# A change to a kernel

A Trainium2 kernel in raw Bass. Each change is traced through the code before it is run; then its result is given, and at the end why.

## The inputs

From the reference program:

~~~python
kernel_name = 'mk_lm_tower_d1_tok_ids512_r4_312ec1'
~~~

The reference program's inputs, by name, type and shape:

~~~text
x: int32 [128, 128]
L0_tok_pos_table: float32 [512, 128]
L0_tok_nest_table: float32 [16, 128]
L0_tok_seg_table: float32 [8, 128]
L0_tok_W: float32 [384, 128]
L0_attn_wq: float32 [128, 8, 64]
L0_attn_bq: float32 [8, 64]
L0_attn_wk: float32 [128, 8, 64]
L0_attn_bk: float32 [8, 64]
L0_attn_wv: float32 [128, 8, 64]
L0_attn_bv: float32 [8, 64]
L0_attn_wo: float32 [8, 64, 128]
L0_attn_bo: float32 [128]
L0_ffn_router_w: float32 [8, 128]
L0_ffn_router_b: float32 [8]
L0_ffn_fc1_w: float32 [8, 512, 128]
L0_ffn_fc1_b: float32 [8, 512]
L0_ffn_fc2_w: float32 [8, 128, 256]
L0_ffn_fc2_b: float32 [8, 128]
~~~

## The kernel

This version passes the check below. Parts that the changes do not touch are left out, as marked.

~~~python
import numpy as np
import concourse.bass as bass
from concourse import mybir
from concourse.alu_op_type import AluOpType as ALU
from contextlib import ExitStack
S = 128
D = 128
HEADS, HD = 8, 64
PAIRS = HEADS // 2
NEST, SEG = 16, 8
PARTS = 3
CODES = PARTS * (NEST + SEG)
EXPERTS, HID = 8, 256
FC1 = 2 * HID
# ... lines 15 to 21 stand in the diff
WBUFS = 4
NEG_INF = -10000000000.0
HUGE = 3.0e38
EPS = 1e-5
LEAD = 64
SW_LEAD = 16
def octet_steps(previous):
    steps = []
# ... lines 30 to 32 left out
    for k in range(OB):
# ... lines 34 to 63 left out
        elif n == 2:
            steps.append(("norm", half + 2))
            late("scatter", g - 1, 2, 5)
        elif n == 3:
# ... lines 68 to 73 stand in the diff
    return [(st[0], st[1] + (OB if st[0] in ("project", "probsT", "mix", "scale1") else 2), *st[2:])
            for st in octet_steps(True) if st[1] < 0]
# ... lines 76 to 78 left out
def build(nc, a, out, codes_dram, xs, pads, spare, nseq):
    F32, F32R, BF16, I32 = mybir.dt.float32, mybir.dt.float32r, mybir.dt.bfloat16, mybir.dt.int32
# ... lines 81 to 83 left out
    octets = nseq // OB
    U32 = mybir.dt.uint32
    NT = nseq * S
# ... lines 87 to 93 stand in the diff
        def sb(name, shape, dt=F32):
            return ctx.enter_context(nc.sbuf_tensor(name, shape, dt))
        def sem(name):
            return ctx.enter_context(nc.semaphore(name))
        led = []
        def led_sem(name):
            s = sem(name)
# ... lines 101 to 128 left out
        kT = [sb(f"kT{i}", [128, PAIRS, GB * S]) for i in range(2)]
        v = [sb(f"v{i}", [S, GB, HEADS * HD]) for i in range(2)]
        taken = [0, 0]
        def scratch(room, parts, cols, dt=F32):
# ... lines 133 to 144 left out
        masked = [sb(f"masked{i}", [S, HEADS, S]) for i in range(2)]
        neg_max = [sb(f"neg_max{i}", [S, HEADS]) for i in range(2)]
        probs = [sb(f"probs{i}", [S, HEADS, S]) for i in range(2)]
# ... lines 148 to 151 left out
        h2 = [sb(f"h2_{i}", [S, GB, D]) for i in range(2)]
# ... lines 153 to 156 left out
        region = sb("region", [S, TOPK, EXPERTS])
# ... lines 158 to 160 left out
        normed2 = [sb(f"normed2_{i}", [S, GB, ROW]) for i in range(2)]
# ... lines 162 to 164 left out
        gap = sb("gap", [S, GB]); gap_exp = sb("gap_exp", [S, GB]); gap_one = sb("gap_one", [S, GB])
        ranks = sb("ranks", [S, 2, TOPK, GB, EXPERTS]); filled = sb("filled", [S, GB + 1, TOPK, EXPERTS])
        rows_f = sb("rows_f", [S, TOPK, GB, EXPERTS]); rows_2 = sb("rows_2", [S, TOPK, GB, EXPERTS]); row_f = sb("row_f", [S, TOPK, GB])
        row = [sb(f"row{i}", [S, TOPK, GB], I32) for i in range(2)]
        ends = sb("ends", [1, LISTS], I32)
        block_no = sb("block_no", [1, PH]); tiles_f = sb("tiles_f", [1, LISTS]); tiles_i = sb("tiles_i", [1, LISTS], I32)
# ... lines 171 to 177 stand in the diff
        is_hi = sb("is_hi", [2, 1])
# ... lines 179 to 189 stand in the diff
        ps = ctx.enter_context(nc.psum_tensor("ps", [128, 8, 512], F32))
        SCORES, PROBST, MIX, QUERY, KEY, VALUE = 0, 2, 4, 5, 6, 7
        s_const = sem("s_const"); s_x = sem("s_x"); s_w = sem("s_w"); s_wqkv = sem("s_wqkv"); s_codes = sem("s_codes")
        s_codes_out = sem("s_codes_out"); s_pads = sem("s_pads"); s_pads_out = sem("s_pads_out"); s_pool = sem("s_pool"); s_dve = sem("s_dve"); s_table_ps = sem("s_table_ps")
        s_table = sem("s_table"); s_whi = sem("s_whi"); s_wlo = sem("s_wlo"); s_bias_v = sem("s_bias_v"); s_bias_o_ps = sem("s_bias_o_ps"); s_bias_o = sem("s_bias_o")
# ... lines 195 to 206 left out
        h2_stored = [led_sem("h2_stored0"), led_sem("h2_stored1")]
        var_ready = led_sem("var_ready"); var2_ready = led_sem("var2_ready"); rstd_ready = led_sem("rstd_ready"); rstd2_ready = led_sem("rstd2_ready")
        bn_done = led_sem("bn_done")
        p_own = sem("p_own")
# ... lines 211 to 216 left out
        gap_one_ready = led_sem("gap_one_ready"); weight0_ready = led_sem("weight0_ready"); weight1_ready = led_sem("weight1_ready")
        ranks_full = led_sem("ranks_full"); ranks_ready = led_sem("ranks_ready")
        filled_step = led_sem("filled_step"); rows_a = led_sem("rows_a"); rows_b = led_sem("rows_b"); rows_c = led_sem("rows_c")
        row_ready = led_sem("row_ready"); filled_next = led_sem("filled_next"); token_ready = led_sem("token_ready")
        scattered = [sem("scattered0"), sem("scattered1")]
        filled_start = led_sem("filled_start"); ends_ready = led_sem("ends_ready"); padded = led_sem("padded")
        table_own = led_sem("table_own"); table_ready = led_sem("table_ready")
        xt_in = [led_sem(f"xt_in{i}") for i in range(XBUFS)]
        w1_in = [led_sem(f"w1_in{i}") for i in range(WBUFS)]
        x3T_full = led_sem("x3T_full"); x3hi_ready = led_sem("x3hi_ready"); x3lo_ready = led_sem("x3lo_ready")
        h1_full = led_sem("h1_full"); h2_full = led_sem("h2_full"); gate_ready = led_sem("gate_ready"); actT_ready = led_sem("actT_ready")
# ... lines 228 to 237 stand in the diff
        @block.sync
        def _(sp):
            for s in led:
                sp.sem_inc(s, LEAD)
# ... lines 242 to 251 left out
            sp.dma_start(bias_o[:], a["bo"].broadcast_to([128, D])).then_inc(s_wqkv, 16)
            sp.dma_start(w_o[:], a["wo"].rearrange("(c p) n -> p c n", c=PAIRS)).then_inc(s_wqkv, 16)
            sp.dma_start(w1_raw[0][:].rearrange("p a b -> p (a b)"), a["w1"][:, 0:EXPERTS * FC1 // 2]).then_inc(s_w1, 16)
            sp.dma_start(w1_raw[1][:].rearrange("p a b -> p (a b)"), a["w1"][:, EXPERTS * FC1 // 2:]).then_inc(s_w1, 16)
            sp.dma_start(w2[:], a["w2"]).then_inc(s_w1, 16)
# ... lines 257 to 262 stand in the diff
            sp.dma_start(cd[nseq:nseq + OB], codes_sb[0:OB]).then_inc(s_codes_out, 16)
            sp.wait_ge(s_codes_out, 32)
            def load_codes(G, par):
# ... lines 266 to 331 stand in the diff
            def link(ins):
                own[0] += 1
                ins.then_inc(p_own, 1)
                pool.wait_ge(p_own, own[0])
            link(pool.memset(ident[:], 0.0))
            link(pool.affine_select(out=ident[:], in_=ident[:], compare_op=ALU.not_equal, fill=1.0, base=0,
                                    pattern=[[-1, 128]], channel_multiplier=1))
            link(pool.memset(causal[:], HUGE))
            link(pool.affine_select(out=causal[:], in_=causal[:], compare_op=ALU.is_ge, fill=NEG_INF, base=0,
                                    pattern=[[-1, 128]], channel_multiplier=1))
            link(pool.memset(ones[:], 1.0))
            link(pool.memset(earlier[:], 1.0))
            link(pool.affine_select(out=earlier[:], in_=earlier[:], compare_op=ALU.is_gt, fill=0.0, base=0,
# ... lines 345 to 358 stand in the diff
            pool.iota(small[:, 0:1], pattern=[[0, 1]], base=0, channel_multiplier=1,
                      allow_small_or_imprecise_dtypes=True).then_inc(s_const, 1)
            def step(o, st):
                kind, i = st[0], st[1]
                if kind == "embed":
# ... lines 364 to 366 left out
                    carry_wait(pool)
                    pool.tensor_scalar(var_eps[:], moments[:, :, 1], EPS, None, ALU.add).then_inc(var_ready, 1)
                    pool.wait_ge(var_ready, LEAD + G + 1)
                    pool.tensor_tensor(rstd[:], var_eps[:], minus_half[:], ALU.pow).then_inc(rstd_ready, 1)
                elif kind == "route_norm":
# ... lines 372 to 374 left out
                    carry_wait(pool)
                    pool.tensor_scalar(var_eps2[:], moments2[:, :, 1], EPS, None, ALU.add).then_inc(var2_ready, 1)
                    pool.wait_ge(var2_ready, LEAD + G + 1)
                    pool.tensor_tensor(rstd2[:], var_eps2[:], minus_half[:], ALU.pow).then_inc(rstd2_ready, 1)
# ... lines 379 to 386 stand in the diff
                    carry_wait(pool)
                    pool.tensor_tensor(probs[par][:, 0:4], probs[par][:, 0:4], inv_sums[par][:, 0:4].unsqueeze(2).broadcast_to([S, 4, S]),
                                       ALU.mult).then_inc(scaled0, 1)
                elif kind == "residual":
# ... lines 391 to 393 left out
                    pool.tensor_tensor(residual[i % 2][:], h[i % 2][:], bias_o[:].unsqueeze(1).broadcast_to([S, GB, D]),
                                       ALU.add).then_inc(residual_ready, 1)
                elif kind == "route_ranks":
                    G = 2 * o + i
                    pool.wait_ge(ranks_ready, LEAD + G + 1)
                    for j in range(GB):
                        pool.tensor_tensor(filled[:, j + 1], filled[:, j], ranks[:, 1, :, j], ALU.add).then_inc(filled_step, 1)
                        pool.wait_ge(filled_step, LEAD + GB * G + j + 1)
                    pool.tensor_tensor(rows_f[:], ranks[:, 0], filled[:, 0:GB].rearrange("p j k e -> p k j e"), ALU.add).then_inc(rows_c, 1)
                    pool.wait_ge(rows_c, LEAD + G + 1)
                    pool.wait_ge(rows_b, LEAD + G)
                    carry_wait(pool)
                    pool.tensor_tensor(rows_2[:], rows_f[:], chosen[:], ALU.mult).then_inc(rows_a, 1)
                    pool.tensor_copy(filled[:, 0], filled[:, GB]).then_inc(filled_next, 1)
                elif kind == "scatter":
                    G, par = 2 * o + i, i % 2
                    pool.wait_ge(row_ready, LEAD + G + 1)
# ... lines 411 to 428 stand in the diff
            pool.wait_ge(filled_start, LEAD + 1)
# ... lines 430 to 433 left out
            with pool.Fori(1, octets) as o:
                for st in octet_steps(True):
                    step(o, st)
            steps = last_steps()
            n = steps.index(("route_ranks", 1)) + 1
            for st in steps[:n]:
                step(octets - 1, st)
            pool.wait_ge(filled_next, LEAD + 2 * octets)
# ... lines 442 to 459 stand in the diff
            act.wait_ge(s_wqkv, 16 * 8)
            nc.scalar.mul(bias_q8[:], bias_qk[:, 0], HD ** -0.5).then_inc(s_whi, 1)
            nc.scalar.copy(w_hi[:], w_raw[:]).then_inc(s_whi, 1)
            def halve(n, z):
                act.wait_ge(x3T_full, LEAD + n + 1)
                act.wait_ge(h2_full, LEAD + n - 1)
                nc.scalar.copy(x3_hi[z], ps[:, XB[z], 0:BLK]).then_inc(x3hi_ready, 1)
            def block_of(n, j, last=False):
                z = j % 2
                act.wait_ge(h1_full, LEAD + n + 1)
# ... lines 470 to 476 stand in the diff
                kind, i = st[0], st[1]
                if kind == "normT":
# ... lines 479 to 482 left out
                    nc.scalar.copy(xT_hi[par][:], ps[:, VALUE]).then_inc(xhi_ready, 1)
                elif kind in ("query", "key"):
# ... lines 485 to 489 left out
                    if kind == "query":
                        nc.scalar.activation(qT[par][:, pair], ps[:, QUERY], ACT.Identity, bias=bias_q8[:, pair:pair + 1],
                                             scale=HD ** -0.5).then_inc(qk_ready, 1)
# ... lines 493 to 514 left out
                elif kind == "probsT":
# ... lines 516 to 518 left out
                    nc.scalar.copy(probsT[:, 0:4], ps[:, PROBST]).then_inc(pTa_ready, 1)
                elif kind == "route_ranks":
                    G = 2 * o + i
                    act.wait_ge(gap_ready, LEAD + G + 1)
                    act.wait_ge(weight1_ready, LEAD + G)
                    nc.scalar.activation(gap_exp[:], gap[:], ACT.Exp).then_inc(gap_exp_ready, 1)
                elif kind == "mix":
# ... lines 526 to 528 left out
                    nc.scalar.copy(mixedT[:], ps[:, MIX]).then_inc(mixT_ready, 1)
            for st in first_steps():
                step(0, st)
            act.wait_ge(s_w1, 16 * 6)
            act.wait_ge(s_ones, 1)
# ... lines 534 to 540 stand in the diff
            with act.Fori(1, octets) as o:
                for st in octet_steps(True):
                    step(o, st)
            for st in last_steps():
                step(octets - 1, st)
            nc.scalar.activation(table_in[:], zeros[:, 0:1], ACT.Silu).then_inc(silu_in, 1)
            act.wait_ge(silu_in, LEAD + 1)
            halve(0, 0)
            with act.Fori(0, TOPK * PH // XBUFS - 1) as i:
                for j in range(XBUFS):
                    block_of(XBUFS * i + j, j)
            for j in range(XBUFS):
                block_of(TOPK * PH - XBUFS + j, j, last=(j == XBUFS - 1))
        @block.vector
        def _(dve):
            own = [0]
            def link(ins):
                own[0] += 1
                ins.then_inc(s_dve, 1)
                dve.wait_ge(s_dve, own[0])
# ... lines 561 to 577 left out
            V.tensor_scalar(codes_sb[:, 0], down[:], 0.0, float(NEST - 1), ALU.max, ALU.min).then_inc(s_codes, 1)
# ... lines 579 to 612 left out
            def step(o, st):
# ... lines 614 to 695 left out
                elif kind == "route_logits":
# ... lines 697 to 708 left out
                    carry_wait(dve)
# ... lines 710 to 712 left out
                elif kind == "route_choose":
                    dve.wait_ge(gap_exp_ready, LEAD + G)
                    V.tensor_tensor(gap[:], top[:, :, 1], top[:, :, 0], ALU.subtract).then_inc(gap_ready, 1)
# ... lines 716 to 721 left out
                    for k in range(2):
                        V.tensor_tensor(chosen[:, k], expert_no[:].unsqueeze(1).broadcast_to([S, GB, EXPERTS]),
                                        top_no[:, :, k:k + 1].broadcast_to([S, GB, EXPERTS]), ALU.is_equal).then_inc(chosen_ready, 1)
                elif kind == "route_weight":
# ... lines 726 to 734 stand in the diff
                    V.tensor_copy(ranks[:], ps[:, KEY, 0:2 * TOPK * GB * EXPERTS].rearrange("p (a k j e) -> p a k j e", a=2, k=TOPK, j=GB)).then_inc(ranks_ready, 1)
                elif kind == "route_rows":
                    dve.wait_ge(rows_a, LEAD + G + 1)
                    dve.wait_ge(row_ready, LEAD + G)
# ... lines 739 to 745 stand in the diff
                dve.wait_ge(ends_ready, LEAD + 1)
                n = [0]
                def link(ins):
                    n[0] += 1
                    ins.then_inc(table_own, 1)
                    dve.wait_ge(table_own, LEAD + n[0])
# ... lines 752 to 756 left out
                for k in range(TOPK):
                    es = slice(k * EXPERTS, (k + 1) * EXPERTS)
                    link(V.tensor_tensor_scan(tiles_end[:, es], tiles_f[:, es], tab_zero[:], 0.0, ALU.add, ALU.add))
                    link(V.tensor_tensor(passed[:], block_no[:].unsqueeze(2).broadcast_to([1, PH, EXPERTS]),
                                         tiles_end[:, es].unsqueeze(1).broadcast_to([1, PH, EXPERTS]), ALU.is_ge))
                    link(V.tensor_reduce(tab_e[:, k], passed[:], AX, ALU.add))
# ... lines 763 to 769 stand in the diff
                                       ALU.mult, ALU.add).then_inc(table_ready, 1)
            def rest(n, z):
                dve.wait_ge(x3hi_ready, LEAD + n + 1)
                V.tensor_tensor(x3_lo[z], ps[:, XB[z], 0:BLK], x3_hi[z].bitcast(F32), ALU.subtract).then_inc(x3lo_ready, 1)
# ... lines 774 to 788 stand in the diff
            for st in first_steps():
                step(0, st)
            dve.wait_ge(s_bhi, 2)
            link(V.tensor_scalar(is_hi[:], small[0:2, 0:1], 0.0, None, ALU.is_equal))
            link(V.tensor_tensor(b2_raw[:], b2_raw[:], b2_hi[:].bitcast(F32), ALU.subtract))
            link(V.tensor_scalar(b2_raw[:], b2_raw[:], small[0:2, 0:1], None, ALU.mult))
            V.scalar_tensor_tensor(b2_parts[:], b2_hi[:].bitcast(F32), is_hi[:], b2_raw[:], ALU.mult, ALU.add).then_inc(s_blo, 1)
# ... lines 796 to 802 stand in the diff
                for st in octet_steps(True):
                    step(o, st)
            for st in last_steps():
                step(octets - 1, st)
            make_table()
            rest(0, 0)
            turns = PH // XBUFS
            for k in range(TOPK):
                for j in range(XBUFS):
                    block_of(XBUFS * k * turns + j, j)
                    if j > 0:
                        give(k, k * turns, j - 1)
                    elif k > 0:
                        give(k - 1, k * turns - 1, XBUFS - 1)
                with dve.Fori(k * turns + 1, (k + 1) * turns - (k == TOPK - 1)) as i:
                    for j in range(XBUFS):
                        block_of(XBUFS * i + j, j)
                        if j > 0:
                            give(k, i, j - 1)
                        else:
                            give(k, i - 1, XBUFS - 1)
            i = TOPK * turns - 1
            for j in range(XBUFS):
                block_of(XBUFS * i + j, j, last=(j == XBUFS - 1))
                if j > 0:
                    give(TOPK - 1, i, j - 1)
                else:
                    give(TOPK - 1, i - 1, XBUFS - 1)
            give(TOPK - 1, i, XBUFS - 1)
        @block.tensor
        def _(pe):
            T = nc.tensor
            pe.wait_ge(s_w, 16 * 4)
# ... lines 836 to 846 left out
            def three(dst, w_hi_, w_lo_, x_hi_, x_lo_):
                T.matmul(dst, w_hi_, x_hi_, start=True, stop=False)
                T.matmul(dst, w_hi_, x_lo_, start=False, stop=False)
                return T.matmul(dst, w_lo_, x_hi_, start=False, stop=True)
            def step(o, st, first=False):
# ... lines 852 to 870 left out
                elif kind == "query":
# ... lines 872 to 877 left out
                    cols = slice(pair * 128, (pair + 1) * 128)
                    three(ps[:, QUERY], w_hi[:, 0, cols], w_lo[:, 0, cols], xT_hi[par][:], xT_lo[par][:]).then_inc(qk_full, 1)
                elif kind == "key":
# ... lines 881 to 888 left out
                    cols = slice(pair * 128, (pair + 1) * 128)
                    three(ps[:, KEY], w_hi[:, 1, cols], w_lo[:, 1, cols], xT_hi[par][:], xT_lo[par][:]).then_inc(qk_full, 1)
                elif kind == "value":
# ... lines 892 to 895 left out
                    cols = slice(j * S, (j + 1) * S)
                    three(ps[:, VALUE], xT_hi[par][:, cols], xT_lo[par][:, cols], w_hi[:, 2], w_lo[:, 2]).then_inc(v_full, 1)
                elif kind == "scores":
# ... lines 899 to 902 left out
                    cols = slice(j * S, (j + 1) * S)
                    for pair in range(PAIRS):
                        for e in range(2):
                            rows = slice(e * HD, (e + 1) * HD)
# ... lines 907 to 950 left out
                elif kind == "route_logits":
                    if i < 1:
                        pe.wait_ge(qk_ready, LEAD + 2 * PAIRS * (G + 2) + 8)
                    pe.wait_ge(s_w1, 16 * 6)
# ... lines 955 to 959 left out
                elif kind == "route_ranks":
                    if i < 0:
                        pe.wait_ge(qk_ready, LEAD + 2 * PAIRS * (G + 3) + 2)
                    pe.wait_ge(chosen_ready, LEAD + TOPK * (G + 1))
                    n = TOPK * GB * EXPERTS
                    T.matmul(ps[:, KEY, 0:n], earlier[:], chosen[:].rearrange("p k j e -> p (k j e)"), start=True, stop=True)
                    T.matmul(ps[:, KEY, n:2 * n], ones[:], chosen[:].rearrange("p k j e -> p (k j e)"), start=True,
# ... lines 967 to 973 stand in the diff
                ins.then_inc(x3T_full, 1)
            def fc1(i, j, side):
# ... lines 976 to 982 stand in the diff
                z = j % 2
                pe.wait_ge(actT_ready, LEAD + 2 * (n + 1))
                pe.wait_ge(y_ready, LEAD + n - 1)
                T.matmul(ps[:, YB[z], 0:BLK], ones_r[:], b2_parts[:, bass.ds(e * D, D)].unsqueeze(1).broadcast_to([2, 2, D]), start=True, stop=False)
                for half in range(2):
                    for r in range(2):
                        ins = T.matmul(ps[:, YB[z], r * D:(r + 1) * D], actT[z][:, half, r * S:(r + 1) * S],
                                       w2[:, bass.ds(e * 2 * D + half * D, D)], start=False, stop=(half == 1 and r == 1))
                ins.then_inc(fc2_full, 1)
            def block_of(i, j, first=False, last=False):
                n, z = XBUFS * i + j, j % 2
                pe.wait_ge(x3lo_ready, LEAD + n + 1)
                pe.wait_ge(w1_in[j % WBUFS], LEAD + 16 * (XBUFS // WBUFS * i + j // WBUFS + 1))
                pe.wait_ge(gate_ready, LEAD + 2 * (n - 1))
                fc1(i, j, 0)
                if not first:
                    entry = pe.value_load(table[0:1, bass.ds(n - 1, 1)], min_val=0, max_val=16 * (BLOCKS - 1) + EXPERTS - 1)
                if not last:
                    rows_in(n + 1, i + (j + 1) // XBUFS, (j + 1) % XBUFS)
                pe.wait_ge(actT_ready, LEAD + 2 * (n - 1))
                fc1(i, j, 1)
                if not first:
                    fc2(n - 1, (j - 1) % XBUFS, entry & (EXPERTS - 1))
# ... lines 1006 to 1009 left out
            with pe.Fori(1, octets) as o:
                for st in octet_steps(True):
                    step(o, st)
            for st in last_steps():
                step(octets - 1, st)
            pe.wait_ge(ranks_ready, LEAD + 2 * octets)
            pe.wait_ge(table_ready, LEAD + 1)
            pe.wait_ge(s_blo, 1)
            rows_in(0, 0, 0)
            turns = TOPK * PH // XBUFS
            for j in range(XBUFS):
                block_of(0, j, first=(j == 0))
            with pe.Fori(1, turns - 1) as i:
                for j in range(XBUFS):
                    block_of(i, j)
            for j in range(XBUFS):
                block_of(turns - 1, j, last=(j == XBUFS - 1))
            n = TOPK * PH - 1
            entry = pe.value_load(table[0:1, n:n + 1], min_val=0, max_val=16 * (BLOCKS - 1) + EXPERTS - 1)
            fc2(n, XBUFS - 1, entry & (EXPERTS - 1))
def kernel(**i):
    import concourse.bacc as bacc
    from concourse.bass_utils import run_bass_kernel_spmd as run
    nc = bacc.Bacc("TRN2", target_bir_lowering=False, num_devices=1)
    i = {k: np.asarray(v) for k, v in i.items()}
    nseq = i["x"].shape[0]
    nest, seg = i["L0_tok_nest_table"].T, i["L0_tok_seg_table"].T
    laid = {
# ... lines 1038 to 1040 left out
        "nestT": np.concatenate([nest] * PARTS + [np.zeros((128, PARTS * SEG), nest.dtype)], axis=1),
        "segT": np.concatenate([np.zeros((128, PARTS * NEST), seg.dtype)] + [seg] * PARTS, axis=1),
        "wq": i["L0_attn_wq"].reshape(D, -1), "wk": i["L0_attn_wk"].reshape(D, -1), "wv": i["L0_attn_wv"].reshape(D, -1),
        "bq": i["L0_attn_bq"].reshape(PAIRS, 128).T, "bk": i["L0_attn_bk"].reshape(PAIRS, 128).T,
        "bv": i["L0_attn_bv"].reshape(PAIRS, 128).T, "bo": i["L0_attn_bo"].reshape(1, -1),
        "wo": i["L0_attn_wo"].reshape(-1, D),
# ... lines 1047 to 1059 stand in the diff
    build(nc, a, out, codes, xs, pads, spare, nseq)
    r = run(nc, [{"in_" + k: v for k, v in laid.items()}], core_ids=[0])
    return r.results[0]["out_h"][0:tokens].reshape(nseq, S, D)
~~~

## The check

Each version is built for the chip and then run in the instruction-level simulator with its race detector on. The run must end, and the outputs must be finite and agree with the reference within bounds. A version can fail by a data race, a semaphore race, a deadlock, NaN or inf, wrong values, a read of memory that it has not written, or a refusal by the build. The simulator fills memory that was never written with NaN and refuses most reads of bytes that still belong to an earlier tile. The race detector takes semaphore waits and drains, with what follows from them, as order. Queue order serves between TensorE's matmuls and transposes, except in the row-tile case below; on another engine it does not order a compute instruction's write after an earlier compute instruction's read, whatever the distance. It also counts as data races, when nothing orders them, two engines on one PSUM bank and 32-partition quadrant, reads included; two matmuls from different row tiles of one tiling mode into one bank and quadrant; and two Pool instructions in which different Q7 cores both read or both write the same 16 partitions, the cores being counted from each operand's start partition. A wait on an engine's compute instruction covers its earlier compute instructions. Most reads of SBUF or PSUM bytes last written under another tensor's name are refused, padding included.

## Change 1, to the kernel above

~~~diff
--- before.py
+++ after.py
@@ -15,7 +15,12 @@
 GB = 4
 OB = 2 * GB
 BLK = 256
-ROW = D + 3
+PART = D + 2
+ROW = 2 * PART
+TOKEN, BASE, TARGET = D + 1, PART, ROW - 1
+WEIGHT = (ROW - 2, D)
+GOES_TO = (TARGET, TOKEN)
+W1ROW = 2 * FC1 + 4
 TOPK = 2
 LISTS = TOPK * EXPERTS
 XBUFS = 8
@@ -68,6 +73,8 @@
             steps.append(("normT", half + 2))
             steps.append(("residual", half + 1))
             late("scatter", g - 1, 5, TOPK * GB)
+        if not previous:
+            steps.extend(("pad", n) for n in ((2 * k, 2 * k + 1) if k < GB else (GB + k,)))
         steps.append(("exp", k, 1))
     return steps
 def last_steps():
@@ -87,7 +94,7 @@
     PH = NT // BLK + EXPERTS
     R = NT + BLK
     PR = EXPERTS * (R + BLK)
-    BLOCKS = TOPK * PR // BLK
+    BLOCKS = PR // BLK
     TRASH = LISTS + EXPERTS
     ctx = ExitStack()
     with ctx:
@@ -171,7 +178,8 @@
         tiles_end = sb("tiles_end", [1, LISTS]); passed = masked[0][0:1].rearrange("p a b -> p (a b)")[:, 0:PH * EXPERTS].rearrange("p (t e) -> p t e", e=EXPERTS)
         tab_zero = sb("tab_zero", [1, EXPERTS]); tab_e = sb("tab_e", [1, TOPK, PH]); tab_b = sb("tab_b", [1, TOPK, PH])
         table = sb("table", [1, TOPK * PH], I32)
-        w1_parts = sb("w1_parts", [D, EXPERTS, 2, FC1], F32R)
+        w1_parts = sb("w1_parts", [D, EXPERTS, W1ROW], F32R)
+        b1_all = sb("b1_all", [128, EXPERTS, 4])
         w1_raw = [kT[1], qT[1]]
         w2 = sb("w2", [128, EXPERTS * 2 * D])
         b2_raw = sb("b2_raw", [2, EXPERTS * D]); b2_hi = sb("b2_hi", [2, EXPERTS * D], F32R); b2_parts = sb("b2_parts", [2, EXPERTS * D], F32R)
@@ -179,11 +187,13 @@
         ones_f = sb("ones_f", [2, S]); ones_r = sb("ones_r", [2, S], F32R)
         table_in = sb("table_in", [S, 1])
         zeros = sb("zeros", [S, D])
-        w1_now = [sb(f"w1_now{i}", [D, 2, FC1], F32R) for i in range(WBUFS)]
-        b1_now = [sb(f"b1_now{i}", [128, 4]) for i in range(XBUFS)]
-        pad_rows = sb("xt", [S, XBUFS, 2, ROW])
-        xt = [pad_rows[:, i] for i in range(XBUFS)]
-        y = [probs[i // 4][:, 2 * (i % 4):2 * (i % 4) + 2] for i in range(XBUFS)]
+        w1_now = [sb(f"w1_now{i}", [D, W1ROW], F32R) for i in range(WBUFS)]
+        b1_now = [w1_now[i][:, 2 * FC1:W1ROW].bitcast(F32) for i in range(WBUFS)]
+        pad_rows = sb("pad_rows", [S, 2, 2, ROW])
+        xt = [t[:].rearrange("p a b -> p (a b)")[:, m * 2 * ROW:(m + 1) * 2 * ROW].rearrange("p (r c) -> p r c", r=2)
+              for t in (*v, kT[0]) for m in range(GB * HEADS * HD // (2 * ROW))][0:XBUFS]
+        y = [t[:].rearrange("p a b -> p (a b)")[:, m * ROW:(m + 1) * ROW].rearrange("p (r c) -> p r c", r=2)
+             for t in (*probs, masked[0]) for m in range(HEADS * S // ROW)][0:XBUFS]
         x3_hi = [xT_hi[0][:, 0:BLK], xT_hi[1][:, 0:BLK]]; x3_lo = [xT_lo[0][:, 0:BLK], xT_lo[1][:, 0:BLK]]
         gate = [masked[1][:, 4 * i:4 * i + 4].rearrange("p (a b) s -> p a (b s)", a=2) for i in range(2)]
         actT = [probsT[:, 4 * i:4 * i + 4].rearrange("p (a b) s -> p a (b s)", a=2) for i in range(2)]
@@ -228,10 +238,10 @@
         fc2_full = led_sem("fc2_full"); y_ready = led_sem("y_ready")
         added = [sem(f"added{i}") for i in range(XBUFS)]
         silu_in = led_sem("silu_in")
-        s_w1 = sem("s_w1"); s_w1hi = sem("s_w1hi"); s_w1lo = sem("s_w1lo"); s_bhi = sem("s_bhi"); s_blo = sem("s_blo"); s_ones = sem("s_ones")
+        s_w1 = sem("s_w1"); s_b1 = sem("s_b1"); s_w1hi = sem("s_w1hi"); s_w1lo = sem("s_w1lo"); s_bhi = sem("s_bhi"); s_blo = sem("s_blo"); s_ones = sem("s_ones")
         s_zero = sem("s_zero"); wait_carried = sem("wait_carried"); s_trash = sem("s_trash")
         block = ctx.enter_context(nc.Block())
-        hview = out[0:NT].rearrange("(g j s) d -> g s j d", j=GB, s=S)
+        xs_parts = xs[1].rearrange("n (a c) -> (n a) c", a=2)
         def carry_wait(eng):
             eng.sem_inc(wait_carried, 1)
         XB, H1, H2, YB = [0, 7], [1, 3], [2, 4], [5, 6]
@@ -257,6 +267,7 @@
             sp.dma_start(w_router[:], a["wr"]).then_inc(s_w1, 16)
             sp.dma_start(bias_r[:], a["br"].broadcast_to([S, EXPERTS])).then_inc(s_w1, 16)
             sp.dma_start(b2_raw[:], a["b2"].broadcast_to([2, EXPERTS * D])).then_inc(s_w1, 16)
+            sp.dma_start(b1_all[:].rearrange("p e c -> p (e c)"), a["b1"]).then_inc(s_b1, 16)
             sp.wait_ge(s_codes, 2)
             cd = codes_dram.rearrange("k (b s) -> b k s", s=S)
             sp.dma_start(cd[0:nseq], codes_sb[:]).then_inc(s_codes_out, 16)
@@ -266,66 +277,74 @@
                 sp.wait_ge(onehot_ready, LEAD + G - 1)
                 sp.dma_start(code_rows[par][0:PARTS * NEST], codes_dram[0:1, bass.ds(G * GB * S, GB * S)].broadcast_to([PARTS * NEST, GB * S])).then_inc(codes_in[par], 16)
                 sp.dma_start(code_rows[par][PARTS * NEST:CODES], codes_dram[1:2, bass.ds(G * GB * S, GB * S)].broadcast_to([PARTS * SEG, GB * S])).then_inc(codes_in[par], 16)
+            def pad_pair(n):
+                sp.wait_ge(s_pads, n + 1)
+                es = slice(2 * (n % 4), 2 * (n % 4) + 2)
+                rows = pad_rows[:].rearrange("p n r c -> p n (r c)")
+                if n < 2 * 4:
+                    sp.dma_start(pads[n // 4 * EXPERTS:(n // 4 + 1) * EXPERTS][es].rearrange("n (p r) c -> p n (r c)", r=2), rows).then_inc(s_trash, 16)
+                    sp.wait_ge(s_trash, 16 * (n + 1))
+                else:
+                    for k in range(TOPK):
+                        idle = xs[k][EXPERTS * R:PR].rearrange("(n p r) c -> p n (r c)", n=EXPERTS, r=2)
+                        sp.dma_start(idle[:, es], rows).then_inc(s_trash, 16)
+                    sp.wait_ge(s_trash, 16 * (2 * n - 6))
+                sp.sem_inc(s_pads_out, 1)
             def octet(o, steps):
                 for st in steps:
                     if st == ("scores", 0):
                         load_codes(2 * o + 2, 0)
                     if st == ("scores", 4):
                         load_codes(2 * o + 3, 1)
+                    if st[0] == "pad":
+                        pad_pair(st[1])
                     if st[0] == "route_norm":
                         G = 2 * o + st[1]
                         sp.wait_ge(h2_ready, LEAD + GB * (G + 1))
-                        sp.dma_start(hview[G], h2[st[1] % 2][:]).then_inc(h2_stored[st[1] % 2], 16)
+                        sp.wait_ge(scattered[st[1] % 2], SW_LEAD + 16 * TOPK * GB * (o + (st[1] - st[1] % 2) // 2))
+                        carry_wait(sp)
+                        sp.dma_start(normed2[st[1] % 2][:, :, BASE:BASE + D], h2[st[1] % 2][:]).then_inc(h2_stored[st[1] % 2], 16)
             def pad():
                 sp.wait_ge(ends_ready, LEAD + 1)
-                sp.wait_ge(s_trash, 16 * 4)
+                sp.wait_ge(s_trash, 16 * 16)
                 carry_wait(sp)
                 for n in range(LISTS):
-                    end = sp.value_load(ends[0:1, n:n + 1], min_val=0, max_val=TOPK * PR - BLK)
-                    sp.dma_start(xs[bass.ds(end, BLK)], pads[n]).then_inc(padded, 16)
+                    end = sp.value_load(ends[0:1, n:n + 1], min_val=0, max_val=PR - BLK)
+                    sp.dma_start(xs[n // EXPERTS][bass.ds(end, BLK)], pads[n]).then_inc(padded, 16)
                 sp.wait_ge(padded, LEAD + 16 * LISTS)
                 for par in range(2):
                     sp.wait_ge(scattered[par], SW_LEAD + 16 * TOPK * GB * octets)
                 sp.wait_ge(table_ready, LEAD + 1)
                 sp.wait_ge(s_w1lo, 2)
-            def load_block(i, j):
+            def load_block(k, i, j):
                 n = XBUFS * i + j
                 sp.wait_ge(added[j], SW_LEAD + 32 * i)
                 carry_wait(sp)
-                sp.wait_ge(h2_full, LEAD + n - WBUFS + 1)
+                sp.wait_ge(actT_ready, LEAD + 2 * (n - WBUFS + 1))
                 carry_wait(sp)
                 entry = sp.value_load(table[0:1, bass.ds(n, 1)], min_val=0, max_val=16 * (BLOCKS - 1) + EXPERTS - 1)
                 first = nc.s_assert_within((entry >> 4) * BLK, 0, (BLOCKS - 1) * BLK)
                 e = nc.s_assert_within(entry & 15, 0, EXPERTS - 1)
-                sp.dma_start(xt[j], xs[bass.ds(first, BLK)].rearrange("(p r) c -> p r c", r=2)).then_inc(xt_in[j], 16)
-                sp.dma_start(b1_now[j][:], a["b1"][bass.ds(e * 128, 128)]).then_inc(xt_in[j], 16)
-                sp.dma_start(w1_now[j % WBUFS][:].bitcast(F32), w1_parts[:, bass.ds(e, 1)].bitcast(F32).rearrange("p a b c -> p (a b) c")).then_inc(w1_in[j % WBUFS], 16)
+                sp.dma_start(xt[j], xs[k][bass.ds(first, BLK)].rearrange("(p r) c -> p r c", r=2)).then_inc(xt_in[j], 16)
+                sp.dma_start(w1_now[j % WBUFS][:].bitcast(F32), w1_parts[:, bass.ds(e, 1)].bitcast(F32).rearrange("p a c -> p (a c)")).then_inc(w1_in[j % WBUFS], 16)
             load_codes(0, 0)
             load_codes(1, 1)
-            for n in range(3):
-                sp.wait_ge(s_pads, n + 1)
-                rows = pad_rows[:].rearrange("p n r c -> p n (r c)")
-                if n < TOPK:
-                    sp.dma_start(pads[n * EXPERTS:(n + 1) * EXPERTS].rearrange("n (p r) c -> p n (r c)", r=2), rows).then_inc(s_trash, 16)
-                else:
-                    for k in range(TOPK):
-                        idle = xs[k * PR + EXPERTS * R:(k + 1) * PR].rearrange("(n p r) c -> p n (r c)", n=EXPERTS, r=2)
-                        sp.dma_start(idle, rows).then_inc(s_trash, 16)
-                sp.wait_ge(s_trash, 16 * (n + 1) if n < TOPK else 16 * 4)
-                if n < TOPK:
-                    sp.sem_inc(s_pads_out, 1)
             octet(0, octet_steps(False))
             with sp.Fori(1, octets) as o:
                 octet(o, octet_steps(True))
             octet(octets - 1, last_steps())
+            sp.wait_ge(s_b1, 16)
+            sp.dma_start(w1_parts[:, :, 2 * FC1:W1ROW].bitcast(F32), b1_all[:]).then_inc(s_b1, 16)
             pad()
-            with sp.Fori(0, TOPK * PH // XBUFS) as i:
+            sp.wait_ge(s_b1, 32)
+            for k in range(TOPK):
                 for j in range(XBUFS):
-                    load_block(i, j)
+                    sp.wait_ge(added[j], SW_LEAD + 32 * k * (PH // XBUFS))
+                with sp.Fori(k * (PH // XBUFS), (k + 1) * (PH // XBUFS)) as i:
+                    for j in range(XBUFS):
+                        load_block(k, i, j)
             for j in range(XBUFS):
                 sp.wait_ge(added[j], SW_LEAD + 32 * (TOPK * PH // XBUFS))
-            for par in range(2):
-                sp.wait_ge(h2_stored[par], LEAD + 16 * octets)
         @block.gpsimd
         def _(pool):
             own = [0]
@@ -345,14 +364,14 @@
                                     pattern=[[1, 128]], channel_multiplier=-1))
             link(pool.iota(expert_no[:], pattern=[[1, EXPERTS]], base=0, channel_multiplier=0,
                       allow_small_or_imprecise_dtypes=True))
-            link(pool.iota(region[:], pattern=[[PR // BLK, TOPK], [R // BLK, EXPERTS]], base=0, channel_multiplier=0,
+            link(pool.iota(region[:], pattern=[[0, TOPK], [R // BLK, EXPERTS]], base=0, channel_multiplier=0,
                       allow_small_or_imprecise_dtypes=True))
             link(pool.tensor_scalar(region[:], region[:], float(BLK), None, ALU.mult))
             link(pool.iota(block_no[:], pattern=[[1, PH]], base=0, channel_multiplier=0,
                       allow_small_or_imprecise_dtypes=True))
             link(pool.memset(tab_zero[:], 0.0))
             link(pool.memset(pad_rows[:], 0.0))
-            link(pool.iota(normed2[1][:, :, D + 2:ROW].bitcast(I32), pattern=[[S, GB], [0, 1]], base=-GB * S, channel_multiplier=1))
+            link(pool.iota(normed2[1][:, :, TOKEN:TOKEN + 1].bitcast(I32), pattern=[[S, GB], [0, 1]], base=-GB * S, channel_multiplier=1))
             pool.memset(ones_f[:], 1.0).then_inc(s_ones, 1)
             pool.memset(zeros[:], 0.0).then_inc(s_zero, 1)
             pool.memset(minus_half[:], -0.5).then_inc(s_pool, 1)
@@ -379,8 +398,16 @@
                     pool.wait_ge(scattered[i % 2], SW_LEAD + 16 * TOPK * GB * (o + (i - i % 2) // 2))
                     pool.wait_ge(token_ready, LEAD + G)
                     carry_wait(pool)
-                    pool.tensor_scalar(normed2[i % 2][:, :, D + 2:ROW].bitcast(I32), normed2[1 - i % 2][:, :, D + 2:ROW].bitcast(I32),
+                    pool.tensor_scalar(normed2[i % 2][:, :, TOKEN:TOKEN + 1].bitcast(I32), normed2[1 - i % 2][:, :, TOKEN:TOKEN + 1].bitcast(I32),
                                        float(GB * S), None, ALU.add).then_inc(token_ready, 1)
+                elif kind == "pad":
+                    if i > 0:
+                        pool.wait_ge(s_pads_out, i)
+                    place = i * 2 * BLK
+                    link(pool.iota(pad_rows[:, :, :, TARGET:ROW].bitcast(I32), pattern=[[2 * BLK, 2], [2, 2], [0, 1]],
+                                   base=2 * (PR + place) + 1, channel_multiplier=4))
+                    pool.iota(pad_rows[:, :, :, TOKEN:TOKEN + 1].bitcast(I32), pattern=[[BLK, 2], [1, 2], [0, 1]], base=NT + place,
+                              channel_multiplier=2).then_inc(s_pads, 1)
                 elif kind == "scale0":
                     b, par = OB * o + i, i % 2
                     pool.wait_ge(inv0_ready, LEAD + b + 1)
@@ -411,18 +438,14 @@
                     pool.wait_ge(weight1_ready, LEAD + G + 1)
                     pool.wait_ge(token_ready, LEAD + G + 1)
                     pool.wait_ge(normed2_ready, LEAD + G + 1)
+                    pool.wait_ge(h2_stored[par], LEAD + 16 * (o + (i - par) // 2 + 1))
                     carry_wait(pool)
                     for k, j in [divmod(n, GB) for n in range(st[2], st[3])]:
-                        pool.indirect_dma_start(xs, bass.IndirectOffsetOnAxis(ap=row[par][:, k, j:j + 1].bitcast(U32), axis=0),
-                                                normed2[par][:, j], None).then_inc(scattered[par], 16)
+                        pool.indirect_dma_start((xs[0], xs_parts)[k], bass.IndirectOffsetOnAxis(ap=row[par][:, k, j:j + 1].bitcast(U32), axis=0),
+                                                normed2[par][:, j, 0:(ROW, PART)[k]], None).then_inc(scattered[par], 16)
             pool.wait_ge(s_zero, 1)
             for n, s in enumerate(scattered + added):
                 pool.dma_start(spare[n:n + 1], zeros[0:1]).then_inc(s, SW_LEAD)
-            for n in range(3):
-                if n > 0:
-                    pool.wait_ge(s_pads_out, n)
-                pool.iota(pad_rows[:, :, :, D + 2:ROW].bitcast(I32), pattern=[[BLK, EXPERTS], [1, 2], [0, 1]], base=NT + n * EXPERTS * BLK,
-                          channel_multiplier=2).then_inc(s_pads, 1)
             pool.wait_ge(s_bias_o, 1)
             pool.wait_ge(s_pool, 1)
             pool.tensor_copy(filled[:, 0], region[:]).then_inc(filled_start, 1)
@@ -442,18 +465,15 @@
             pool.tensor_copy(ends[:], filled[0:1, 0].rearrange("p k e -> p (k e)")).then_inc(ends_ready, 1)
             for st in steps[n:]:
                 step(octets - 1, st)
-            for par in range(2):
-                pool.wait_ge(h2_stored[par], LEAD + 16 * octets)
             for k in range(TOPK):
-                for j in range(XBUFS):
-                    pool.wait_ge(added[j], SW_LEAD + 32 * k * (PH // XBUFS))
                 with pool.Fori(k * (PH // XBUFS), (k + 1) * (PH // XBUFS)) as i:
                     for j in range(XBUFS):
                         pool.wait_ge(y_ready, LEAD + XBUFS * i + j + 1)
                         carry_wait(pool)
                         for r in range(2):
-                            pool.indirect_dma_start(out, bass.IndirectOffsetOnAxis(ap=xt[j][:, r, D + 2:ROW].bitcast(U32), axis=0),
-                                                    y[j][:, r], None, compute_op=ALU.add).then_inc(added[j], 16)
+                            pool.indirect_dma_start((xs_parts, out)[k],
+                                                    bass.IndirectOffsetOnAxis(ap=xt[j][:, r, GOES_TO[k]:GOES_TO[k] + 1].bitcast(U32), axis=0),
+                                                    y[j][:, r, 0:(PART, D)[k]], None).then_inc(added[j], 16)
         @block.scalar
         def _(act):
             act.wait_ge(s_zero, 1)
@@ -470,7 +490,7 @@
                 act.wait_ge(actT_ready, LEAD + 2 * (n - 1))
                 for f in range(2):
                     nc.scalar.activation(gate[z][:, f], ps[:, H1[z], f * BLK:(f + 1) * BLK], ACT.Silu,
-                                         bias=b1_now[j][:, f:f + 1]).then_inc(gate_ready, 1)
+                                         bias=b1_now[j % WBUFS][:, f:f + 1]).then_inc(gate_ready, 1)
                     if f == 0 and not last:
                         halve(n + 1, 1 - z)
             def step(o, st):
@@ -534,7 +554,7 @@
             nc.scalar.copy(ones_r[:], ones_f[:]).then_inc(s_bhi, 1)
             nc.scalar.copy(b2_hi[:], b2_raw[:]).then_inc(s_bhi, 1)
             for n in range(2):
-                nc.scalar.copy(w1_parts[:, n * EXPERTS // 2:(n + 1) * EXPERTS // 2, 0], w1_raw[n][:]).then_inc(s_w1hi, 1)
+                nc.scalar.copy(w1_parts[:, n * EXPERTS // 2:(n + 1) * EXPERTS // 2, 0:FC1], w1_raw[n][:]).then_inc(s_w1hi, 1)
             act.wait_ge(s_w1lo, 2)
             for st in octet_steps(False):
                 step(0, st)
@@ -726,9 +746,9 @@
                     dve.wait_ge(gap_exp_ready, LEAD + G + 1)
                     V.tensor_scalar(gap_one[:], gap_exp[:], 1.0, None, ALU.add).then_inc(gap_one_ready, 1)
                     dve.wait_ge(gap_one_ready, LEAD + G + 1)
-                    V.reciprocal(normed2[par][:, :, D], gap_one[:]).then_inc(weight0_ready, 1)
+                    V.reciprocal(normed2[par][:, :, WEIGHT[0]], gap_one[:]).then_inc(weight0_ready, 1)
                     dve.wait_ge(weight0_ready, LEAD + G + 1)
-                    V.tensor_tensor(normed2[par][:, :, D + 1], gap_exp[:], normed2[par][:, :, D], ALU.mult).then_inc(weight1_ready, 1)
+                    V.tensor_tensor(normed2[par][:, :, WEIGHT[1]], gap_exp[:], normed2[par][:, :, WEIGHT[0]], ALU.mult).then_inc(weight1_ready, 1)
                 elif kind == "route_ranks":
                     dve.wait_ge(ranks_full, LEAD + G + 1)
                     dve.wait_ge(rows_c, LEAD + G)
@@ -739,7 +759,10 @@
                     V.tensor_reduce(row_f[:], rows_2[:], AX, ALU.add).then_inc(rows_b, 1)
                     dve.wait_ge(rows_b, LEAD + G + 1)
                     dve.wait_ge(scattered[par], SW_LEAD + 16 * TOPK * GB * (o + (i - par) // 2))
-                    V.tensor_copy(row[par][:], row_f[:]).then_inc(row_ready, 1)
+                    V.tensor_copy(row[par][:, 0], row_f[:, 0])
+                    V.tensor_scalar(row[par][:, 1], row_f[:, 1], 2.0, None, ALU.mult)
+                    V.tensor_scalar(normed2[par][:, :, TARGET:ROW].bitcast(I32), row_f[:, 1].unsqueeze(2), 2.0, 1.0,
+                                    ALU.mult, ALU.add).then_inc(row_ready, 1)
             def group_turn(o, i):
                 return o + (0 if i >= 0 else -1)
             def make_table():
@@ -763,7 +786,6 @@
                     link(V.tensor_tensor(passed[:], passed[:], tiles_f[:, es].unsqueeze(1).broadcast_to([1, PH, EXPERTS]), ALU.mult))
                     link(V.tensor_reduce(tab_b[:, k], passed[:], AX, ALU.add))
                     link(V.tensor_tensor(tab_b[:, k], block_no[:], tab_b[:, k], ALU.subtract))
-                    link(V.tensor_scalar(tab_b[:, k], tab_b[:, k], float(k * PR // BLK), None, ALU.add))
                 link(V.scalar_tensor_tensor(tab_b[:], tab_e[:], float(R // BLK), tab_b[:], ALU.mult, ALU.add))
                 link(V.tensor_scalar(tab_e[:], tab_e[:], float(EXPERTS - 1), None, ALU.min))
                 V.scalar_tensor_tensor(table[:], tab_b[:].rearrange("p k t -> p (k t)"), 16.0, tab_e[:].rearrange("p k t -> p (k t)"),
@@ -774,15 +796,17 @@
             def give(k, i, j):
                 dve.wait_ge(fc2_full, LEAD + XBUFS * i + j + 1)
                 dve.wait_ge(added[j], SW_LEAD + 32 * i)
-                V.tensor_tensor(y[j][:], ps[:, YB[j % 2], 0:BLK].rearrange("p (r d) -> p r d", r=2),
-                                xt[j][:, :, D + k:D + k + 1].broadcast_to([S, 2, D]), ALU.mult).then_inc(y_ready, 1)
+                for r in range(2):
+                    ins = V.scalar_tensor_tensor(y[j][:, r, 0:D], ps[:, YB[j % 2], r * D:(r + 1) * D], xt[j][:, r, WEIGHT[k]:WEIGHT[k] + 1],
+                                                 xt[j][:, r, BASE:BASE + D], ALU.mult, ALU.add)
+                ins.then_inc(y_ready, 1)
             def block_of(n, j, last=False):
                 z = j % 2
                 dve.wait_ge(h2_full, LEAD + n + 1)
                 dve.wait_ge(fc2_full, LEAD + n - 1)
                 for f in range(2):
                     dve.wait_ge(gate_ready, LEAD + 2 * n + f + 1)
-                    V.scalar_tensor_tensor(actT[z][:, f], ps[:, H2[z], f * BLK:(f + 1) * BLK], b1_now[j][:, 2 + f:3 + f], gate[z][:, f],
+                    V.scalar_tensor_tensor(actT[z][:, f], ps[:, H2[z], f * BLK:(f + 1) * BLK], b1_now[j % WBUFS][:, 2 + f:3 + f], gate[z][:, f],
                                            ALU.add, ALU.mult).then_inc(actT_ready, 1)
                     if f == 0 and not last:
                         rest(n + 1, 1 - z)
@@ -796,7 +820,7 @@
             for n in range(2):
                 dve.wait_ge(s_w1hi, n + 1)
                 es = slice(n * EXPERTS // 2, (n + 1) * EXPERTS // 2)
-                V.tensor_tensor(w1_parts[:, es, 1], w1_raw[n][:], w1_parts[:, es, 0].bitcast(F32), ALU.subtract).then_inc(s_w1lo, 1)
+                V.tensor_tensor(w1_parts[:, es, FC1:2 * FC1], w1_raw[n][:], w1_parts[:, es, 0:FC1].bitcast(F32), ALU.subtract).then_inc(s_w1lo, 1)
             for st in octet_steps(False):
                 step(0, st)
             with dve.Fori(1, octets) as o:
@@ -967,7 +991,7 @@
                              stop=True).then_inc(ranks_full, 1)
             def rows_in(n, i, j):
                 z = j % 2
-                pe.wait_ge(xt_in[j], LEAD + 32 * (i + 1))
+                pe.wait_ge(xt_in[j], LEAD + 16 * (i + 1))
                 pe.wait_ge(x3lo_ready, LEAD + n - 1)
                 for r in range(2):
                     ins = T.transpose(ps[:, XB[z], r * S:(r + 1) * S], xt[j][:, r, 0:D], ident[:])
@@ -976,7 +1000,8 @@
                 z, bank, full = j % 2, (H1, H2)[side], (h1_full, h2_full)[side]
                 for f in range(2):
                     cols = slice(side * HID + f * 128, side * HID + (f + 1) * 128)
-                    ins = three(ps[:, bank[z], f * BLK:(f + 1) * BLK], w1_now[j % WBUFS][:, 0, cols], w1_now[j % WBUFS][:, 1, cols],
+                    lows = slice(FC1 + side * HID + f * 128, FC1 + side * HID + (f + 1) * 128)
+                    ins = three(ps[:, bank[z], f * BLK:(f + 1) * BLK], w1_now[j % WBUFS][:, cols], w1_now[j % WBUFS][:, lows],
                                 x3_hi[z], x3_lo[z])
                 ins.then_inc(full, 1)
             def fc2(n, j, e):
@@ -1047,13 +1072,14 @@
         "wr": i["L0_ffn_router_w"].T, "br": i["L0_ffn_router_b"].reshape(1, -1),
         "w1": i["L0_ffn_fc1_w"].transpose(2, 0, 1).reshape(D, -1),
         "w2": i["L0_ffn_fc2_w"].reshape(EXPERTS, D, 2, 128).transpose(3, 0, 2, 1).reshape(128, -1),
-        "b1": i["L0_ffn_fc1_b"].reshape(EXPERTS, 4, 128).transpose(0, 2, 1).reshape(EXPERTS * 128, 4), "b2": i["L0_ffn_fc2_b"].reshape(1, -1),
+        "b1": i["L0_ffn_fc1_b"].reshape(EXPERTS, 4, 128).transpose(2, 0, 1).reshape(128, -1), "b2": i["L0_ffn_fc2_b"].reshape(1, -1),
     }
     laid = {k: np.ascontiguousarray(v) for k, v in laid.items()}
     a = {k: nc.dram_tensor("in_" + k, v.shape, mybir.dt.from_np(v.dtype), kind="ExternalInput").ap() for k, v in laid.items()}
     tokens = nseq * S
     out = nc.dram_tensor("out_h", (tokens + (LISTS + EXPERTS) * BLK, D), mybir.dt.float32, kind="ExternalOutput").ap()
-    xs = nc.dram_tensor("xs", (LISTS * (tokens + 2 * BLK), ROW), mybir.dt.float32, kind="Internal").ap()
+    xs = [nc.dram_tensor(f"xs{k}", (EXPERTS * (tokens + 2 * BLK) + k * (LISTS + EXPERTS) * BLK, ROW), mybir.dt.float32, kind="Internal").ap()
+          for k in range(TOPK)]
     pads = nc.dram_tensor("pads", (LISTS, BLK, ROW), mybir.dt.float32, kind="Internal").ap()
     spare = nc.dram_tensor("spare", (2 + XBUFS, D), mybir.dt.float32, kind="Internal").ap()
     codes = nc.dram_tensor("codes", (2, (nseq + OB) * S), mybir.dt.bfloat16, kind="Internal").ap()
~~~

### Trace

**Step 1. Hunks in order.**
- Constants: `PART = 130`, `ROW = 260`, `TOKEN = 129`, `BASE = 130`, `WEIGHT = (258, 128)`, `TARGET = 259`, `W1ROW = 1028`.
- Steps: "pad" steps enter the first octet. `BLOCKS` is halved.
- Buffers: `w1_parts` and `w1_now` are flat with 4 bias columns. `b1_all` is new. `b1_now` becomes a view, `pad_rows` is smaller, `xt` moves onto `v` and `kT[0]`, `y` onto `probs` and `masked[0]`.
- `s_b1` and the view `xs_parts` are new. `hview` goes.
- SP: `b1_all` load, `pad_pair`, h2 into `normed2`, per-list `xs[k]`, `load_block(k, i, j)` with one `xt_in` DMA, and a wait on all `added[j]` before each k.
- Pool: region pattern, the token column, pad iotas, scatter widths, and plain scatters to `(xs_parts, out)[k]`. Its waits on `added` at the head of each k are removed.
- ACT: bias index and the w1 hi slice.
- DVE: weight columns, three row writes, the table without its k offset, `give` with a base, and the lo slice.
- PE: `xt_in` counts 16 per trip, and `fc1` has flat slices.
- Host: `b1` layout, and two `xs` tensors.

**Step 2. Pad counts.** For k = 0..3 the steps give n = 0..7, and for k = 4..7 they give 8..11, twelve in all. `s_trash` after n = 7 is 128. At n = 8 two DMAs bring 160, and the wait is 16 * (16 - 6) = 160. At n = 11 it is 256, which `pad()` asks as `16 * 16`. Pool waits `s_pads_out >= i` before rewriting `pad_rows`, and SP raises it only after the `s_trash` wait. The counts agree.

**Step 3. Pad indices.** The TARGET iota gives 2 * (PR + place + 256n + 2p + r) + 1. The last place is 11 * 512 = 5632, so the highest row is PR + 6143. `xs[1]` has 24 * 256 = 6144 rows past PR, so this fits. TOKEN reaches NT + 6143, and `out` has NT + 6144 rows.

**Step 4. Row layout.** List 0 scatters all 260 columns into `xs[0]`. List 1 scatters columns 0:130 to part `2 * row`, which carries x, weight 1 at 128 and the token at 129. Phase 0 writes weight 0 times the expert result plus h2 to part `2 * row + 1`, so it lands at BASE in `xs[1]`. Does it carry unwritten bytes? `give` writes `y[..., 0:D]` and the scatter takes 130 columns. The last two belong to `probs` or `masked[0]`, which attention filled under those names. They land at 258 and 259, which phase 1 never uses.

**Step 5. New buffers.** 2048 // 520 = 3 gives 9 `xt` views, and 1024 // 260 = 3 gives 9 `y` views, cut to 8 each. Could SP load over `v` while PE still reads it? `pad()` waits for every `scattered`, which follows the last `normed2_ready` and the stored h2, hence the final projection. `passed` lies in `masked[0]`, but its readers are `link`ed on DVE before `give`. Space: `xt` to `pad_rows` saves 4224 bytes, `normed2` adds 4128, and the w1 and bias items net 192, so growth is small.

**Step 6. h2 into normed2.** SP waits `h2_ready` and `scattered` for G - 2, and the scatter waits `h2_stored` at `16 * (o + (i - par) // 2 + 1)`. For i = -1 this gives 16 * o, the previous octets' odd groups. DVE's TARGET write waits the same `scattered`, and `row_ready` on the third instruction covers the first two.

**Step 7. Bias and weights.** `s_b1` is waited at 16 before the second DMA and at 32 before any load. `b1_now[j % WBUFS]` is reused by n + 4 after `actT_ready >= LEAD + 2 * (n + 1)`, which follows both DVE reads, ACT's `gate_ready` and PE's `fc1`. ACT sees the bias because PE waited `w1_in` before `h1_full`. `W1ROW` slices match the copies.

**Step 8. give.** One input is in PSUM, the other and the pointer scalar in SBUF, which is legal for VectorE by the PSUM page's limit of one PSUM tensor input. The wait on `added[j]` covers the previous scatter out of `y[j]`.

**Step 9. Phase boundary.** Does SP's new barrier agree with PE's lookahead? Let P = PH // 8. PH blocks make phase 0, numbered 0..8P-1. For k = 1 SP runs, before any load,
`sp.wait_ge(added[j], SW_LEAD + 32 * k * (PH // XBUFS))`
for all eight j. Each block adds 32 to `added[j]`, starting from 16. So `added[7]` must reach 16 + 32P, which needs the scatter of block 8P-1, the last of phase 0.

That scatter waits `y_ready >= LEAD + 8P`, raised by `give` for block 8P-1. It waits `fc2_full >= LEAD + 8P`, raised by PE's `fc2(8P-1)`.

**Step 10. PE at that place.** `block_of(i, j)` issues `fc1(i, j, 0)`, then `rows_in(n + 1, ...)`, then `fc1(i, j, 1)`, then `fc2(n - 1, ...)`. A middle trip, n = 3: `rows_in(4)` needs `xt_in[4] >= LEAD + 16`, and SP loads that freely. At n = 8P-1 (i = P-1, j = 7) the call is `rows_in(8P, P, 0)`, with
`pe.wait_ge(xt_in[0], LEAD + 16 * (i + 1))` = LEAD + 16(P + 1).
Phase 0 gives `xt_in[0]` only LEAD + 16P. The next 16 come from `load_block(1, P, 0)`, behind SP's barrier. `fc2(8P-1)` stands in `block_of` of n = 8P, after this wait. Even `fc1(8P-1, side 1)` stands behind it, and so does `fc2(8P-2)`.

**Step 11. Is there a way out?** PE's loops are `block_of(0, j)`, `Fori(1, turns - 1)` and the last turn. Only the very last block has `last=True`, so there is no break at 8P. The four left-out lines stand before the octet loop. DVE is no help: it calls `give(k - 1, k * turns - 1, XBUFS - 1)` after `block_of(8P, 0)`, itself waiting `h2_full` for block 8P. Inside `block_of(8P-1)`, `rest(n + 1)` also waits for `x3hi_ready` of 8P. `added` has no other incrementer than the initial 16 and Pool's scatters. Before the change only Pool's scatter into `out` stood behind the phase wait, while SP loaded ahead. The cycle is SP on `added`, Pool on `y_ready`, DVE and ACT on block 8P's rows, PE on `xt_in[0]`.

**Step 12. Weighing.** The cycle holds on every schedule, whatever the routing, since the block counts are fixed. Nothing traced before the boundary shows a race, an illegal operand or an unwritten read. The forecast is a hang at the end of phase 0, with PE in `rows_in(PH)` and SP at the `added` barrier.

Verdict before the run: it deadlocks (chance of passing: 3 in 100).

### Result

The version deadlocked.

~~~text
DeadlockException: Deadlock detected!
simulate(): machine quiescent with 5 timeline(s) still parked — deadlock:
  Core 0: PE waits for SP, SP waits for PL, PL waits for DVE, DVE waits for PE.
  The program has branches, so an instruction said to be still to come may never run.
  Core 0: PE is stuck at I-6733 (EventSemaphore, just before kernel.py:997): xt_in0 (Sem189) is 208 and must be >= 224. SP I-1004 (DMACopy, kernel.py:328) would add 16, but comes 17 instructions after I-953, where SP is stuck.
  Core 0: SP is stuck at I-953 (EventSemaphore): added6 (Sem216) is 272 and must be >= 304. PL I-1986 (DMACopy, kernel.py:474) adds 16 on each pass of its loop, and PL is stuck in that loop at I-1983; 3 more instructions would add to it.
  Core 0: PL is stuck at I-1983 (EventSemaphore, just before kernel.py:474): y_ready (Sem209) is 134 and must be >= 135. DVE I-3952 (TensorScalarPtr, kernel.py:800) adds 1 on each pass of its loop, and DVE is stuck in that loop at I-4092; 32 more instructions would add to it.
  Core 0: DVE is stuck at I-4092 (EventSemaphore, just before kernel.py:809): h2_full (Sem205) is 135 and must be >= 136. PE I-6238 (Matmult, kernel.py:874) adds 1 on each pass of its loop, and PE is stuck in that loop at I-6733; 15 more instructions would add to it.
  Core 0: ACT is stuck at I-2819 (EventSemaphore, just before kernel.py:486): x3T_full (Sem201) is 136 and must be >= 137. PE I-6231 (Matmult, kernel.py:997) adds 1 on each pass of its loop, and PE is stuck in that loop at I-6733; 14 more instructions would add to it.
~~~

## Trying a fix

Steps 9 to 11 found it: PE's xt_in0 (208, needs 224) waits on SP, SP's added6 (272, needs 304) on Pool, and y_ready 134 on DVE and PE. The repair must drain the block pipeline between phases on PE, ACT and DVE, since SP's barrier protects xs[1].

~~~diff
--- before.py
+++ after.py
@@ -566,10 +566,11 @@
             nc.scalar.activation(table_in[:], zeros[:, 0:1], ACT.Silu).then_inc(silu_in, 1)
             act.wait_ge(silu_in, LEAD + 1)
-            halve(0, 0)
-            with act.Fori(0, TOPK * PH // XBUFS - 1) as i:
+            for k in range(TOPK):
+                halve(k * PH, 0)
+                with act.Fori(k * (PH // XBUFS), (k + 1) * (PH // XBUFS) - 1) as i:
+                    for j in range(XBUFS):
+                        block_of(XBUFS * i + j, j)
                 for j in range(XBUFS):
-                    block_of(XBUFS * i + j, j)
-            for j in range(XBUFS):
-                block_of(TOPK * PH - XBUFS + j, j, last=(j == XBUFS - 1))
+                    block_of((k + 1) * PH - XBUFS + j, j, last=(j == XBUFS - 1))
         @block.vector
         def _(dve):
@@ -830,14 +831,12 @@
                 step(octets - 1, st)
             make_table()
-            rest(0, 0)
             turns = PH // XBUFS
             for k in range(TOPK):
+                rest(k * PH, 0)
                 for j in range(XBUFS):
                     block_of(XBUFS * k * turns + j, j)
                     if j > 0:
                         give(k, k * turns, j - 1)
-                    elif k > 0:
-                        give(k - 1, k * turns - 1, XBUFS - 1)
-                with dve.Fori(k * turns + 1, (k + 1) * turns - (k == TOPK - 1)) as i:
+                with dve.Fori(k * turns + 1, (k + 1) * turns - 1) as i:
                     for j in range(XBUFS):
                         block_of(XBUFS * i + j, j)
@@ -846,12 +845,12 @@
                         else:
                             give(k, i - 1, XBUFS - 1)
-            i = TOPK * turns - 1
-            for j in range(XBUFS):
-                block_of(XBUFS * i + j, j, last=(j == XBUFS - 1))
-                if j > 0:
-                    give(TOPK - 1, i, j - 1)
-                else:
-                    give(TOPK - 1, i - 1, XBUFS - 1)
-            give(TOPK - 1, i, XBUFS - 1)
+                i = (k + 1) * turns - 1
+                for j in range(XBUFS):
+                    block_of(XBUFS * i + j, j, last=(j == XBUFS - 1))
+                    if j > 0:
+                        give(k, i, j - 1)
+                    else:
+                        give(k, i - 1, XBUFS - 1)
+                give(k, i, XBUFS - 1)
         @block.tensor
         def _(pe):
@@ -1041,16 +1040,17 @@
             pe.wait_ge(table_ready, LEAD + 1)
             pe.wait_ge(s_blo, 1)
-            rows_in(0, 0, 0)
-            turns = TOPK * PH // XBUFS
-            for j in range(XBUFS):
-                block_of(0, j, first=(j == 0))
-            with pe.Fori(1, turns - 1) as i:
+            turns = PH // XBUFS
+            for k in range(TOPK):
+                rows_in(k * PH, k * turns, 0)
                 for j in range(XBUFS):
-                    block_of(i, j)
-            for j in range(XBUFS):
-                block_of(turns - 1, j, last=(j == XBUFS - 1))
-            n = TOPK * PH - 1
-            entry = pe.value_load(table[0:1, n:n + 1], min_val=0, max_val=16 * (BLOCKS - 1) + EXPERTS - 1)
-            fc2(n, XBUFS - 1, entry & (EXPERTS - 1))
+                    block_of(k * turns, j, first=(j == 0))
+                with pe.Fori(k * turns + 1, (k + 1) * turns - 1) as i:
+                    for j in range(XBUFS):
+                        block_of(i, j)
+                for j in range(XBUFS):
+                    block_of((k + 1) * turns - 1, j, last=(j == XBUFS - 1))
+                n = (k + 1) * PH - 1
+                entry = pe.value_load(table[0:1, n:n + 1], min_val=0, max_val=16 * (BLOCKS - 1) + EXPERTS - 1)
+                fc2(n, XBUFS - 1, entry & (EXPERTS - 1))
 def kernel(**i):
     import concourse.bacc as bacc
~~~

The last block of phase 0 no longer looks ahead, and its fc2 and give run before any wait for block PH. All scatters can finish, so SP's barrier opens. Counts stay global, and each block still gets one rows_in, halve, rest, fc2 and give. The buffer waits at the restart are already met. The main risk is a race or wrong value in phase 1, which the failed run never reached. Chance of passing: 80 in 100.

The patched version passed the check.

The run confirms that the drain at the list boundary ends the deadlock, and that list 1 then agrees with the reference; the patched version was not run on a chip. The patch cures the fault and keeps SP's barrier. It gives up the lookahead from block 71 into block 72, which the barrier rules out anyway. The hunks for PE, ACT and DVE were tested only together.

## Why change 1 failed

The deciding rule comes from the code's semaphores: a wait can end only if no increment that it needs is queued behind it, through any chain of engines. Before the change list 1's rows did not depend on list 0's results. SP loaded ahead over the boundary, and only Pool's scatter into `out` stood behind the phase wait, so one pipeline over both lists was safe. A chip would hang too, since its engines obey the same waits.

The trace in hindsight. The forecast of a hang was right, and steps 9 and 10 decided it. With P = 9 step 10's expressions for `xt_in[0]` give the message's 208 and 224.
Step 11 is false in "DVE and ACT on block 8P's rows". Only ACT waits for block 72's rows. DVE waits for `h2_full` of block 71, before it reaches `rest(72)`.
Step 9 holds for `added[7]`; SP waits for the eight counts in the order of j, so it stopped at `added6`, whose last increment is for block 70 and is caught in the same cycle.
The patched version settles the pad counts, layout and buffer doubts of steps 2 to 8 for this check, as it keeps those lines.

To carry over. When a change puts a barrier between two phases on the loading engine, check whether any consumer's software pipeline asks for the next phase's first block before issuing the work that the barrier waits for; trace the last block of the first phase on every engine.
